# A change to a kernel

A Trainium2 kernel in raw Bass. Each change is traced through the code before it is run; then its result is given, and at the end why.

## The inputs

From the reference program:

~~~python
kernel_name = 'mk_recurrent_d1_jaxref_r8_e8dd9a'
~~~

The reference program's inputs, by name, type and shape:

~~~text
L0_attn_x: float32 [2, 2048, 128]
L0_attn_time_decay: float32 [16, 1]
L0_attn_time_first: float32 [16, 1]
L0_attn_time_mix: float32 [1, 1, 128]
L0_attn_Wk: float32 [128, 128]
L0_attn_Wv: float32 [128, 128]
L0_attn_Wr: float32 [128, 128]
L0_attn_Wo: float32 [128, 128]
L0_ffn_Wg: float32 [128, 8]
L0_ffn_bg: float32 [8]
L0_ffn_W1: float32 [8, 128, 512]
L0_ffn_b1: float32 [8, 512]
L0_ffn_W2: float32 [8, 512, 128]
L0_ffn_b2: float32 [8, 128]
~~~

## The kernel

This version passes the check below. Parts that the changes do not touch are left out, as marked.

~~~python
from contextlib import ExitStack
import concourse.bass as bass
from concourse import mybir
F32 = mybir.dt.float32
BF16 = mybir.dt.bfloat16
F16 = mybir.dt.float16
I32 = mybir.dt.int32
ALU = mybir.AluOpType
ACT = mybir.ActivationFunctionType
AX = mybir.AxisListType
P = 128
BATCH, T = 2, 2048
TOK = BATCH * T
NT = TOK // P
BLK = 512
TPB = BLK // P
NB = TOK // BLK
NBB = NB // BATCH
HEADS = 16
HEAD = P // HEADS
E = 8
HID = 512
HC = HID // P
RING = 4
NS = -(-(NT + E - 1) // RING) * RING
TURNS = NS // RING
SPARE = NS * P
STAT = 6
LN_EPS = 1e-5
K_EPS = 1e-16
K_CLAMP = 60.0
TAYLOR = 9
SMALL_DECAY = 0.5
BR = 3 * E
class Steps:
    def __init__(self, eng, sem):
        self.eng, self.sem, self.n = eng, sem, 0
    def link(self, ins):
        ins.then_inc(self.sem, 1)
        self.n = self.n + 1
        self.eng.wait_ge(self.sem, self.n)
def mixture_kernel(nc, x, time_decay, time_first, time_mix, Wk, Wv, Wr, Wo, Wg, bg, W1, b1, W2, b2, out):
    ctx = ExitStack()
    with ctx:
        def sb(name, shape, dt=F32):
            return ctx.enter_context(nc.sbuf_tensor(name, shape, dt))
        def bank(name):
            return ctx.enter_context(nc.psum_tensor(name, [P, BLK], F32))
        def sem(name):
            return ctx.enter_context(nc.semaphore(name))
        xn_rows = nc.dram_tensor("xn_rows", [TOK, P], F32).ap()
        g_rows = nc.dram_tensor("g_rows", [TOK + SPARE, P], F32).ap()
        x_sb = sb("x_sb", [P, NT, P])
# ... lines 54 to 57 left out
        kT = sb("kT", [P, TOK])
        vT = sb("vT", [P, TOK])
        rT = sb("rT", [P, TOK])
        g_sb = kT[:, :].rearrange("p (n d) -> p n d", d=P)
# ... lines 62 to 67 left out
        bias_nat = sb("bias_nat", [P, (E * HID + E * P) // P])
        bias_r = sb("bias_r", [P, 2, (E * HID + E * P) // P])
        bias_part = sb("bias_part", [P, 3, (E * HID + E * P) // P], BF16)
        bias_mat = sb("bias_mat", [BR, HID + P], BF16)
        tmix = sb("tmix", [P, 1])
        omt = sb("omt", [P, 1])
        tdec = sb("tdec", [P, 1])
        tfir = sb("tfir", [P, 1])
        dec = sb("dec", [P, 1])
        small = sb("small", [P, 1])
        large = sb("large", [P, 1])
        ydec = sb("ydec", [P, 1])
        minus_over_n = sb("minus_over_n", [P, TAYLOR])
        ytab = sb("ytab", [P, TAYLOR])
        ser = sb("ser", [P, 1])
        a_exp = sb("a_exp", [P, 1])
# ... lines 84 to 87 left out
        ones = sb("ones", [P, P], BF16)
        keep = sb("keep", [P, NB])
        stats = sb("stats", [P, NT, STAT])
# ... lines 91 to 99 left out
        first = sb("first", [P, E])
# ... lines 101 to 114 left out
        pos_i = sb("pos_i", [P, 3, NT], I32)
        hi_f = sb("hi_f", [P, NT])
        lo_f = sb("lo_f", [P, NT])
        iota_s = sb("iota_s", [P, NS])
        padrow = sb("padrow", [P, NS])
        iota_h = sb("iota_h", [P, P], F16)
        tokc = sb("tokc", [P, NT])
        ohlo = sb("ohlo", [P, NT, P], F16)
        ohhi = sb("ohhi", [P, 2, NT, NS], F16)
        inv = sb("inv", [P, 2, NS])
        gidx_f = sb("gidx_f", [P, NS])
        pad_f = sb("pad_f", [P, 2, NS])
        gidx = sb("gidx", [P, NS], I32)
# ... lines 128 to 142 left out
        gout = [sb(f"gout{j}", [P, P]) for j in range(RING)]
        zk = sb("zk", [P, BLK + 1])
        zkv = sb("zkv", [P, BLK + 1])
        ohhi_f = ohhi[:, :, :, :].rearrange("p a n s -> p (a n s)").bitcast(F32)
        hidT = [ohhi_f[:, m * HID:(m + 1) * HID] for m in range(2)]
        rw = sb("rw", [P, BLK])
        ohlo_f = ohlo[:, :, :].rearrange("p n s -> p (n s)").bitcast(F32)
        den, rden, num, signum = (ohlo_f[:, m * BLK:(m + 1) * BLK] for m in range(4))
        psX, psH0, psH1, psT0, psT1, psY, psS, psG = [bank(f"ps{i}") for i in range(8)]
        psH, psT = [psH0, psH1], [psT0, psT1]
        psXg, psYe = [psX, psT0], [psY, psT1]
        ld_x = [sem("ld_x0"), sem("ld_x1")]
        ld_proj = sem("ld_proj")
        ld_small = sem("ld_small")
        ld_w1 = sem("ld_w1")
        ld_w2 = sem("ld_w2")
        bias_rows_in = sem("bias_rows_in")
        consts = sem("consts")
        pool_step = sem("pool_step")
        dve_step = sem("dve_step")
        act_step = sem("act_step")
        bias_split = sem("bias_split")
        dec_ready = sem("dec_ready")
        omt_ready = sem("omt_ready")
        wT_ps = sem("wT_ps")
        wT_ready = sem("wT_ready")
        var_ready = sem("var_ready")
# ... lines 170 to 178 left out
        gates = sem("gates")
        oh_ready = sem("oh_ready")
        prefix_ready = sem("prefix_ready")
        onehots = sem("onehots")
        inv_ps = sem("inv_ps")
        idx_ready = sem("idx_ready")
        experts_ready = sem("experts_ready")
        kvr_ps = [sem("k_ps"), sem("v_ps"), sem("r_ps")]
        kvr_out = [sem("k_out"), sem("v_out"), sem("r_out")]
        gidx_staged = sem("gidx_staged")
        sidx_staged = sem("sidx_staged")
        gathered = [sem(f"gathered{j}") for j in range(RING)]
        scattered = [sem(f"scattered{j}") for j in range(RING)]
# ... lines 192 to 198 left out
        g_ready = sem("g_ready")
        sig_ready = sem("sig_ready")
        k_capped = sem("k_capped")
# ... lines 202 to 204 left out
        rw_ready = sem("rw_ready")
        s_ps = sem("s_ps")
        s_ready = sem("s_ready")
        g_loaded = [sem("g_loaded0"), sem("g_loaded1")]
        prod_ready = sem("prod_ready")
        out_pool = sem("out_pool")
        out_dve = sem("out_dve")
        stored = sem("stored")
        NCONST = 15
        x_v = x.rearrange("b (n p) d -> p (b n) d", p=P)
        out_v = out.rearrange("b (n p) d -> p (b n) d", p=P)
        xn_v = xn_rows.rearrange("(n p) d -> p n d", p=P)
        g_v = g_rows[0:TOK, :].rearrange("(n p) d -> p n d", p=P)
        HALF = NT // 2
        block = ctx.enter_context(nc.Block())
        @block.sync
        def _(sp):
            for b in range(BATCH):
                sp.dma_start(x_sb[:, b * HALF:(b + 1) * HALF, :],
                             x_v[:, b * HALF:(b + 1) * HALF, :]).then_inc(ld_x[b], 16)
            sp.wait_ge(ld_small, 16 * 7)
            sp.wait_ge(ld_proj, 16 * 4)
            sp.dma_start(w1[:, :, :], W1.rearrange("e d h -> d e h")).then_inc(ld_w1, 16)
            sp.dma_start(w2[:, :, :], W2.rearrange("e (c p) d -> p (e c) d", p=P)).then_inc(ld_w2, 16)
            sp.wait_ge(bias_split, 1)
            n1 = E * HID // P
            for j in range(3):
                rows = bias_mat[j * E:(j + 1) * E, :]
                sp.dma_start(rows[:, 0:HID].rearrange("e (p c) -> e p c", c=n1),
                             bias_part[:, j, 0:n1]).then_inc(bias_rows_in, 16)
                sp.dma_start(rows[:, HID:].rearrange("e (p c) -> e p c", c=E),
                             bias_part[:, j, n1:]).then_inc(bias_rows_in, 16)
            for b in range(BATCH):
                sp.wait_ge(xn_pool, NBB * (b + 1))
                sp.wait_ge(xn_dve, NBB * (b + 1))
                sp.dma_start(xn_v[:, b * HALF:(b + 1) * HALF, :],
                             xn_sb[:, b * HALF:(b + 1) * HALF, :]).then_inc(xn_stored, 16)
            for j in range(RING):
                sp.wait_ge(scattered[j], 16 * TURNS)
            sp.wait_ge(rw_ready, NB)
            for b in range(BATCH):
                sp.dma_start(g_sb[:, b * HALF:(b + 1) * HALF, :],
                             g_v[:, b * HALF:(b + 1) * HALF, :]).then_inc(g_loaded[b], 16)
            for c in range(NB):
                if c % 2:
                    sp.wait_ge(out_pool, c // 2 + 1)
                else:
                    sp.wait_ge(out_dve, c // 2 + 1)
                sp.dma_start(out_v[:, c * TPB:(c + 1) * TPB, :],
                             g_sb[:, c * TPB:(c + 1) * TPB, :]).then_inc(stored, 16)
            sp.wait_ge(stored, 16 * NB)
        @block.gpsimd
        def _(pool):
# ... lines 258 to 277 left out
            g.iota(iota_h[:, :], pattern=[[1, P]], base=0, channel_multiplier=0,
                   allow_small_or_imprecise_dtypes=True).then_inc(consts, 1)
            g.iota(iota_s[:, :], pattern=[[1, NS]], base=0, channel_multiplier=0,
                   allow_small_or_imprecise_dtypes=True).then_inc(consts, 1)
            g.iota(tokc[:, :], pattern=[[P, NT]], base=-TOK // 2, channel_multiplier=1,
                   allow_small_or_imprecise_dtypes=True).then_inc(consts, 1)
            g.iota(padrow[:, :], pattern=[[P, NS]], base=TOK, channel_multiplier=1,
                   allow_small_or_imprecise_dtypes=True).then_inc(consts, 1)
            g.iota(row_i[:, 0:1], pattern=[[0, 1]], base=0, channel_multiplier=1).then_inc(consts, 1)
            g.memset(zk[:, :], 0.0)
            g.memset(zkv[:, :], 0.0).then_inc(consts, 1)
            pool.wait_ge(ln_ready, 1)
            for k in range(NB):
                for j in range(2):
                    n = k * TPB + j
                    last = g.tensor_scalar(xn_sb[:, n, :], x_sb[:, n, :], rstd[:, n:n + 1], nbias[:, n:n + 1],
                                           ALU.mult, ALU.add)
                last.then_inc(xn_pool, 1)
            def counted(count):
                return count if isinstance(count, int) else pool.compute_val(count)
            def stage_gather(i, j):
                pool.wait_ge(xgT_ps, i * RING + (j + 2))
                g.tensor_copy(gi[:, j:j + 2], gidx[:, bass.ds((i + 1) * RING + j, 2)]).then_inc(gidx_staged, 1)
            def gather(i, j):
                staged = counted(i * 2 + (j // 2 + 1))
# ... lines 303 to 306 left out
            def stage_scatter(i, j):
                if not isinstance(i, int) or i:
                    pool.wait_ge(scattered[j], i * 16)
                    pool.wait_ge(scattered[j + 1], i * 16)
                g.tensor_copy(si[:, j:j + 2], sidx[:, bass.ds(i * RING + j, 2)]).then_inc(sidx_staged, 1)
            def scatter(i, j):
                gated = counted(i * RING + (j + 1))
                staged = counted(i * 2 + (j // 2 + 1))
                pool.wait_ge(idx_ready, 1)
                pool.wait_ge(g_ready, gated)
                pool.wait_ge(sidx_staged, staged)
                g.indirect_dma_start(g_rows, bass.IndirectOffsetOnAxis(si[:, j:j + 1], 0), gout[j][:, :],
                                     None).then_inc(scattered[j], 16)
            pool.wait_ge(idx_ready, 1)
            pool.wait_ge(xn_stored, 16 * BATCH)
            g.tensor_copy(gi[:, :], gidx[:, 0:RING]).then_inc(pool_step, 1)
            pool.wait_ge(pool_step, step.n + 1)
            for j in range(RING):
                g.indirect_dma_start(xg[j][:, :], None, xn_rows,
                                     bass.IndirectOffsetOnAxis(gi[:, j:j + 1], 0)).then_inc(gathered[j], 16)
            def turn(i, first=False, last=False):
                for j in range(RING):
                    if j % 2 == 0:
                        if not last:
                            stage_gather(i, j)
                        if j == 2:
                            stage_scatter(i, 0)
                        elif not first:
                            stage_scatter(i - 1, 2)
                    if not last:
                        gather(i, j)
                    if j >= 2:
                        scatter(i, j - 2)
                    elif not first:
                        scatter(i - 1, j + 2)
            turn(0, first=True)
            turn(1)
            with pool.Fori(2, TURNS - 1) as i:
                turn(i)
            turn(TURNS - 1, last=True)
            stage_scatter(TURNS - 1, 2)
            for j in range(2, RING):
                scatter(TURNS - 1, j)
            for c in range(1, NB, 2):
                pool.wait_ge(prod_ready, c + 1)
                g.tensor_tensor(g_sb[:, c * TPB:(c + 1) * TPB, :], g_sb[:, c * TPB:(c + 1) * TPB, :],
                                x_sb[:, c * TPB:(c + 1) * TPB, :], ALU.add).then_inc(out_pool, 1)
        @block.vector
        def _(dve):
            v = nc.vector
            step = Steps(dve, dve_step)
            for b in range(BATCH):
                dve.wait_ge(ld_x[b], 16)
                for n in range(b * HALF, (b + 1) * HALF):
                    last = v.bn_stats(stats[:, n, :], x_sb[:, n, :])
            step.link(last)
            dve.wait_ge(ld_small, 16 * 7)
            dve.wait_ge(consts, NCONST)
            v.tensor_scalar(omt[:, :], tmix[:, :], -1.0, 1.0, ALU.mult, ALU.add).then_inc(omt_ready, 1)
            step.link(v.tensor_copy(bias_part[:, 0, :], bias_nat[:, :]))
            step.link(v.tensor_tensor(bias_r[:, 0, :], bias_nat[:, :], bias_part[:, 0, :], ALU.subtract))
            step.link(v.tensor_copy(bias_part[:, 1, :], bias_r[:, 0, :]))
            step.link(v.tensor_tensor(bias_r[:, 1, :], bias_r[:, 0, :], bias_part[:, 1, :], ALU.subtract))
            v.tensor_copy(bias_part[:, 2, :], bias_r[:, 1, :]).then_inc(bias_split, 1)
            dve.wait_ge(dec_ready, 1)
            step.link(v.tensor_scalar(ydec[:, :], dec[:, :], SMALL_DECAY, None, ALU.min))
            v.tensor_scalar(small[:, :], dec[:, :], SMALL_DECAY, None, ALU.is_le)
            step.link(v.tensor_scalar(ytab[:, :], minus_over_n[:, :], ydec[:, 0:1], None, ALU.mult))
            v.tensor_scalar(large[:, :], small[:, :], -1.0, 1.0, ALU.mult, ALU.add)
            step.link(v.tensor_scalar(ser[:, :], ytab[:, TAYLOR - 1:TAYLOR], 1.0, None, ALU.add))
            for n in range(TAYLOR - 1, 0, -1):
                step.link(v.tensor_scalar(ser[:, :], ser[:, :], ytab[:, n - 1:n], 1.0, ALU.mult, ALU.add))
            step.link(v.tensor_tensor(ser[:, :], ser[:, :], small[:, :], ALU.mult))
            step.link(v.scalar_tensor_tensor(out=a[:, :], in0=a_exp[:, :], scalar=large[:, 0:1],
                                             in1=ser[:, :], op0=ALU.mult, op1=ALU.add))
            v.tensor_tensor(msum[:, :], stats[:, :, 1], stats[:, :, 4], ALU.add)
            step.link(v.tensor_tensor(mdif[:, :], stats[:, :, 1], stats[:, :, 4], ALU.subtract))
            v.tensor_tensor(var[:, :], stats[:, :, 2], stats[:, :, 5], ALU.add)
# ... lines 385 to 409 left out
            for k in range(NB):
                for j in range(2, TPB):
                    n = k * TPB + j
                    last = v.tensor_scalar(xn_sb[:, n, :], x_sb[:, n, :], rstd[:, n:n + 1], nbias[:, n:n + 1],
                                           ALU.mult, ALU.add)
                last.then_inc(xn_dve, 1)
                if k >= 2:
                    if k == 2:
                        dve.wait_ge(omt_ready, 1)
                    mix_shifted(k - 2)
            mix_shifted(NB - 2)
            mix_shifted(NB - 1)
            dve.wait_ge(gates, NB)
            gate_ps = psG[:, 0:NT * E].rearrange("p (n e) -> p n e", e=E)
            step.link(v.tensor_tensor(logit[:, :, :], gate_ps, bgb[:, :].unsqueeze(1).to_broadcast([P, NT, E]),
# ... lines 425 to 436 left out
            EN = E * NT
# ... lines 438 to 453 left out
            v.tensor_scalar(pos_i[:, 1, :], pos_i[:, 0, :], 7, None, ALU.logical_shift_right)
            step.link(v.tensor_scalar(pos_i[:, 2, :], pos_i[:, 0, :], P - 1, None, ALU.bitwise_and))
            v.tensor_copy(hi_f[:, :], pos_i[:, 1, :])
            step.link(v.tensor_copy(lo_f[:, :], pos_i[:, 2, :]))
            step.link(v.tensor_tensor(ohhi[:, 1, :, :], iota_s[:, :].unsqueeze(1).to_broadcast([P, NT, NS]),
                                      hi_f[:, :].unsqueeze(2).to_broadcast([P, NT, NS]), ALU.is_equal))
            v.tensor_tensor(ohhi[:, 0, :, :], ohhi[:, 1, :, :],
                            tokc[:, :].unsqueeze(2).to_broadcast([P, NT, NS]), ALU.mult)
            for n in range(NT):
                last = v.tensor_scalar(ohlo[:, n, :], iota_h[:, :], lo_f[:, n:n + 1], None, ALU.is_equal)
            last.then_inc(onehots, 1)
            step.link(v.tensor_tensor(ecmp[:, :, :], iota_s[:, :].unsqueeze(2).to_broadcast([P, NS, E]),
                                      end_t[:, :].unsqueeze(1).to_broadcast([P, NS, E]), ALU.is_ge))
            step.link(v.tensor_reduce(esum[:, :], ecmp[:, :, :], AX.X, ALU.add))
            step.link(v.tensor_scalar(row_i[:, 1:2], row_i[:, 0:1], E - 1, None, ALU.bitwise_and))
            step.link(v.tensor_copy(row_e[:, :], row_i[:, 1:2]))
            v.tensor_scalar(sel[:, :], esum[0:BR, :], float(E - 1), row_e[:, 0:1], ALU.min, ALU.is_equal)
            v.tensor_scalar(etab[:, :], esum[:, :], float(E - 1), None, ALU.min).then_inc(experts_ready, 1)
            def cap_keys(b):
                dve.wait_ge(kvr_out[0], NBB * (b + 1))
                v.tensor_scalar(kT[:, b * T:(b + 1) * T], kT[:, b * T:(b + 1) * T], K_CLAMP, None,
                                ALU.min).then_inc(k_capped, 1)
            cap_keys(0)
            dve.wait_ge(inv_ps, 1)
            step.link(v.tensor_copy(inv[:, :, :].rearrange("p a s -> p (a s)"), psG[:, 0:2 * NS]))
            step.link(v.scalar_tensor_tensor(out=gidx_f[:, :], in0=inv[:, 1, :], scalar=float(TOK // 2),
                                             in1=inv[:, 0, :], op0=ALU.mult, op1=ALU.add))
            v.tensor_copy(gidx[:, :], gidx_f[:, :])
            step.link(v.tensor_tensor(pad_f[:, 0, :], inv[:, 1, :], padrow[:, :], ALU.mult))
            step.link(v.tensor_tensor(pad_f[:, 1, :], padrow[:, :], pad_f[:, 0, :], ALU.subtract))
            v.tensor_tensor(sidx[:, :], pad_f[:, 1, :], gidx_f[:, :], ALU.add).then_inc(idx_ready, 1)
            cap_keys(1)
            def gate_rows(i, j, reused):
                dve.wait_ge(sgm_ready, i * RING + (j + 1))
                if reused:
                    dve.wait_ge(scattered[j], i * 16)
                v.tensor_tensor(gout[j][:, :], psYe[j % 2][:, 0:P], sgm[j % 2][:, :],
                                ALU.mult).then_inc(g_ready, 1)
            def select_expert(i, j):
                return v.tensor_copy(sel_t[j][:, :], sel[:, bass.ds(i * RING + j, 1)].to_broadcast([BR, P]))
# ... lines 494 to 525 left out
            LOOP_STEPS = 6
            done = [0]
            step0 = step.n
            def turn(i, first=False, last=False, attends=False):
                done[0] = 0
                for j in range(RING):
                    if attends:
                        attend(i, j)
                    if j < RING - 2:
                        if not first or j:
                            select_expert(i, j + 2)
                    elif not last:
                        select_expert(i + 1, j - 2)
                    if j:
                        gate_rows(i, j - 1, reused=not first)
                    elif not first:
                        gate_rows(i - 1, RING - 1, reused=not isinstance(i, int) or i > 1)
# ... lines 543 to 545 left out
            turn(0, first=True)
            dve.wait_ge(k_ready, BATCH)
            dve.wait_ge(kvr_out[1], NB)
            turn(1, attends=True)
            with dve.Fori(2, TURNS - 1) as i:
                turn(i, attends=True)
            turn(TURNS - 1, last=True)
            gate_rows(TURNS - 1, RING - 1, reused=True)
            dve.wait_ge(s_ready, NB)
            for c in range(NB):
                if c % NBB == 0:
                    dve.wait_ge(g_loaded[c // NBB], 16)
                cols = slice(c * TPB, (c + 1) * TPB)
                v.tensor_tensor(g_sb[:, cols, :], g_sb[:, cols, :], s_sb[:, cols, :],
                                ALU.mult).then_inc(prod_ready, 1)
                if c % 2 == 0:
                    dve.wait_ge(prod_ready, c + 1)
                    v.tensor_tensor(g_sb[:, cols, :], g_sb[:, cols, :], x_sb[:, cols, :],
                                    ALU.add).then_inc(out_dve, 1)
        @block.scalar
        def _(act):
# ... lines 567 to 587 left out
            for k in range(NB):
                b, c = divmod(k, NBB)
                act.wait_ge(xnT_ps, k + 1)
                s.copy(xnT[:, b, 1 + c * BLK:1 + (c + 1) * BLK], psT[k % 2][:, :]).then_inc(xnT_ready, 1)
                s.mul(xmT[:, k * BLK:(k + 1) * BLK], psT[k % 2][:, :], tmix[:, 0:1]).then_inc(mixed_a, 1)
            def kvr(k):
                here = bass.ds(k * BLK, BLK)
                for t, (dst, ps) in enumerate(((kT, psH0), (vT, psH1), (rT, psY))):
                    act.wait_ge(kvr_ps[t], k + 1)
                    s.copy(dst[:, here], ps[:, :]).then_inc(kvr_out[t], 1)
            with act.Fori(0, NB) as k:
                kvr(k)
            def exp_k(b):
                act.wait_ge(k_capped, b + 1)
                s.activation(kT[:, b * T:(b + 1) * T], kT[:, b * T:(b + 1) * T], ACT.Exp).then_inc(k_ready, 1)
            def expert(i, j):
                return act.value_load(etab[0:1, bass.ds(i * RING + j, 1)], min_val=0, max_val=E - 1)
            def copy_w1(i, j):
                e = expert(i, j)
                s.copy(w1e[j % 2][:, :], w1[:, bass.ds(e, 1), :].rearrange("p o h -> p (o h)"))
            def copy_xgT(i, j):
                act.wait_ge(xgT_ps, i * RING + (j + 1))
                s.copy(xgT[j % 2][:, :], psXg[j % 2][:, 0:P]).then_inc(layer1_in, 1)
            def copy_w2(i, j):
                e = expert(i, j)
                s.copy(w2e[j % 2][:, :], w2[:, bass.ds(e * HC, HC), :].rearrange("p c d -> p (c d)"))
            def relu(i, j):
                act.wait_ge(hid_ps, i * RING + (j + 1))
                s.activation(hidT[j % 2][:, :], psH[j % 2][:, :], ACT.Relu).then_inc(hid_ready, 1)
            def sigmoid_y(i, j):
                act.wait_ge(y_ps, i * RING + (j + 1))
                if not isinstance(i, int) or i * RING + j >= 2:
                    act.wait_ge(g_ready, i * RING + (j - 1))
                s.activation(sgm[j % 2][:, :], psYe[j % 2][:, 0:P], ACT.Sigmoid).then_inc(sgm_ready, 1)
            def copy_s(i):
                act.wait_ge(s_ps, i - 1)
                s.copy(s_sb[:, bass.ds((i - 2) * TPB, TPB), :], psS[:, :].rearrange("p (n d) -> p n d", d=P)
                       ).then_inc(s_ready, 1)
            def turn(i, first=False, last=False, attends=False, projects=False):
                for j in range(RING):
                    if j < RING - 1:
                        copy_xgT(i, j + 1)
                    elif not last:
                        copy_xgT(i + 1, 0)
                    relu(i, j)
                    if j < RING - 2:
                        copy_w1(i, j + 2)
                    elif not last:
                        copy_w1(i + 1, j - 2)
                    if attends and j == 0:
                        here = bass.ds((i - 1) * BLK, BLK)
                        s.activation(rT[:, here], rT[:, here], ACT.Sigmoid).then_inc(sig_ready, 1)
                    if attends and j == 1:
                        act.wait_ge(den_ready, i)
                        s.activation(den[:, :], den[:, :], ACT.Copy, bias=K_EPS).then_inc(den_eps, 1)
                    if projects and j == 2:
                        copy_s(i)
                    if j:
                        sigmoid_y(i, j - 1)
                    elif not first:
                        sigmoid_y(i - 1, RING - 1)
                    if j < RING - 1:
                        copy_w2(i, j + 1)
                    elif not last:
                        copy_w2(i + 1, 0)
            act.wait_ge(experts_ready, 1)
            act.wait_ge(ld_w1, 16)
            exp_k(0)
            act.wait_ge(inv_ps, 1)
            copy_w1(0, 0)
            copy_xgT(0, 0)
            copy_w1(0, 1)
            act.wait_ge(ld_w2, 16)
            copy_w2(0, 0)
            exp_k(1)
            turn(0, first=True)
            act.wait_ge(kvr_out[2], NB)
            act.wait_ge(xn_stored, 16 * BATCH)
            turn(1, attends=True)
            with act.Fori(2, TURNS - 1) as i:
                turn(i, attends=True, projects=True)
            turn(TURNS - 1, last=True, projects=True)
            sigmoid_y(TURNS - 1, RING - 1)
        @block.tensor
        def _(pe):
            t = nc.tensor
            pe.wait_ge(consts, NCONST)
            pe.wait_ge(ld_proj, 16 * 4)
            for m in range(4):
                last = t.transpose(psX[:, m * P:(m + 1) * P], wnat[:, m, :], ident[:, :])
            last.then_inc(wT_ps, 1)
            def logits(k):
                b, c = divmod(k, NBB)
                pe.wait_ge(xnT_ready, k + 1)
                for j in range(TPB):
                    n = k * TPB + j
                    c0 = 1 + c * BLK + j * P
                    last = t.matmul(psG[:, n * E:(n + 1) * E], xnT[:, b, c0:c0 + P], wg[:, :],
                                    start=True, stop=True)
                last.then_inc(gates, 1)
# ... lines 688 to 701 left out
            def kvr(k, first=False):
                pe.wait_ge(xm_ready, k + 1)
                for m, ps in enumerate((psH0, psH1, psY)):
                    if not first:
                        pe.wait_ge(kvr_out[m], k)
                    t.matmul(ps[:, :], wT[:, m, :], xmT[:, bass.ds(k * BLK, BLK)],
                             start=True, stop=True).then_inc(kvr_ps[m], 1)
            def prefix():
                pe.wait_ge(oh_ready, 1)
                EN = E * NT
                ohf = oh[:, :, :].rearrange("p e n -> p (e n)")
                t.matmul(psS[:, 0:EN], upper[:, :], ohf, start=True, stop=True)
                t.matmul(psS[:, EN:2 * EN], ones[:, :], ohf, start=True, stop=True).then_inc(prefix_ready, 1)
            kvr(0, first=True)
            prefix()
            with pe.Fori(1, NB - 2) as k:
                kvr(k)
            pe.wait_ge(onehots, 1)
            for n in range(NT):
                last = t.matmul(psG[:, 0:2 * NS].rearrange("p (a s) -> p a s", a=2), ohlo[:, n, :],
                                ohhi[:, :, n, :], start=(n == 0), stop=(n == NT - 1))
            last.then_inc(inv_ps, 1)
            for k in range(NB - 2, NB):
                kvr(k)
            def transpose_rows(i, j):
                pe.wait_ge(gathered[j], (i + 1) * 16)
                t.transpose(psXg[j % 2][:, 0:P], xg[j][:, :], ident[:, :]).then_inc(xgT_ps, 1)
            def layer1(i, j):
# ... lines 730 to 740 left out
            def layer2(i, j):
                pe.wait_ge(hid_ready, i * RING + (j + 1))
                for c in range(HC):
                    cols = slice(c * P, (c + 1) * P)
                    t.matmul(psYe[j % 2][:, 0:P], hidT[j % 2][:, cols], w2e[j % 2][:, cols],
                             start=(c == 0), stop=False)
                t.matmul(psYe[j % 2][:, 0:P], sel_t[j][:, :], bias_mat[:, HID:],
                         start=False, stop=True).then_inc(y_ps, 1)
            def project(i):
                pe.wait_ge(rw_ready, i - 1)
                if not isinstance(i, int) or i > 2:
                    pe.wait_ge(s_ready, i - 2)
                for j in range(TPB):
                    last = t.matmul(psS[:, j * P:(j + 1) * P], rw[:, j * P:(j + 1) * P], wT[:, 3, :],
                                    start=True, stop=True)
                last.then_inc(s_ps, 1)
            def turn(i, first=False, last=False, projects=False):
                for j in range(RING):
                    if j < RING - 1:
                        transpose_rows(i, j + 1)
                    elif not last:
                        transpose_rows(i + 1, 0)
                    layer1(i, j)
                    if j:
                        layer2(i, j - 1)
                    elif not first:
                        layer2(i - 1, RING - 1)
                    if projects and j == 1:
                        project(i)
# ... lines 770 to 776 left out
            with pe.Fori(3, TURNS - 1) as i:
                turn(i, projects=True)
            turn(TURNS - 1, last=True, projects=True)
            pe.wait_ge(g_ready, NS - 2)
            layer2(TURNS - 1, RING - 1)
_INS = ['L0_attn_x', 'L0_attn_time_decay', 'L0_attn_time_first', 'L0_attn_time_mix', 'L0_attn_Wk', 'L0_attn_Wv',
        'L0_attn_Wr', 'L0_attn_Wo', 'L0_ffn_Wg', 'L0_ffn_bg', 'L0_ffn_W1', 'L0_ffn_b1', 'L0_ffn_W2', 'L0_ffn_b2']
def kernel(**inputs):
    import numpy as _np
    import concourse.bacc as _bacc
    from concourse import mybir as _mybir
    from concourse.bass_utils import run_bass_kernel_spmd as _run
    nc = _bacc.Bacc("TRN2", target_bir_lowering=False, num_devices=1)
    arrays, args = {}, []
    for name in _INS:
        arr = _np.ascontiguousarray(inputs[name])
        arrays[f"in_{name}"] = arr
        args.append(nc.dram_tensor(f"in_{name}", arr.shape, _mybir.dt.from_np(arr.dtype), kind="ExternalInput").ap())
    args.append(nc.dram_tensor("out_x", (BATCH, T, P), F32, kind="ExternalOutput").ap())
    mixture_kernel(nc, *args)
    r = _run(nc, [arrays], core_ids=[0])
    return r.results[0]["out_x"]
~~~

## The check

Each version is built for the chip and then run in the instruction-level simulator with its race detector on. The run must end, and the outputs must be finite and agree with the reference within bounds. A version can fail by a data race, a semaphore race, a deadlock, NaN or inf, wrong values, a read of memory that it has not written, or a refusal by the build. The simulator fills memory that was never written with NaN and refuses most reads of bytes that still belong to an earlier tile.

## Change 1, to the kernel above

~~~diff
--- before.py
+++ after.py
@@ -22,13 +22,17 @@
 HID = 512
 HC = HID // P
 RING = 4
-NS = -(-(NT + E - 1) // RING) * RING
-TURNS = NS // RING
+SLOTS = NT + E - 1
+TURNS = -(-SLOTS // RING)
+LAST = SLOTS - (TURNS - 1) * RING
+NS = TURNS * RING
 SPARE = NS * P
+XLOADS = 4
 STAT = 6
 LN_EPS = 1e-5
 K_EPS = 1e-16
 K_CLAMP = 60.0
+WARM_UP = 14
 TAYLOR = 9
 SMALL_DECAY = 0.5
 BR = 3 * E
@@ -120,8 +124,10 @@
         iota_h = sb("iota_h", [P, P], F16)
         tokc = sb("tokc", [P, NT])
         ohlo = sb("ohlo", [P, NT, P], F16)
-        ohhi = sb("ohhi", [P, 2, NT, NS], F16)
-        inv = sb("inv", [P, 2, NS])
+        ohhi = sb("ohhi", [P, 2 * NT, NS], F16)
+        inv = sb("inv", [P, NS])
+        upper_half = sb("upper_half", [P, NS])
+        presence = sb("presence", [P, NS])
         gidx_f = sb("gidx_f", [P, NS])
         pad_f = sb("pad_f", [P, 2, NS])
         gidx = sb("gidx", [P, NS], I32)
@@ -143,7 +149,7 @@
         gout = [sb(f"gout{j}", [P, P]) for j in range(RING)]
         zk = sb("zk", [P, BLK + 1])
         zkv = sb("zkv", [P, BLK + 1])
-        ohhi_f = ohhi[:, :, :, :].rearrange("p a n s -> p (a n s)").bitcast(F32)
+        ohhi_f = ohhi[:, :, :].rearrange("p n s -> p (n s)").bitcast(F32)
         hidT = [ohhi_f[:, m * HID:(m + 1) * HID] for m in range(2)]
         rw = sb("rw", [P, BLK])
         ohlo_f = ohlo[:, :, :].rearrange("p n s -> p (n s)").bitcast(F32)
@@ -151,7 +157,7 @@
         psX, psH0, psH1, psT0, psT1, psY, psS, psG = [bank(f"ps{i}") for i in range(8)]
         psH, psT = [psH0, psH1], [psT0, psT1]
         psXg, psYe = [psX, psT0], [psY, psT1]
-        ld_x = [sem("ld_x0"), sem("ld_x1")]
+        ld_x = [sem(f"ld_x{j}") for j in range(XLOADS)]
         ld_proj = sem("ld_proj")
         ld_small = sem("ld_small")
         ld_w1 = sem("ld_w1")
@@ -163,6 +169,7 @@
         act_step = sem("act_step")
         bias_split = sem("bias_split")
         dec_ready = sem("dec_ready")
+        decay_ready = sem("decay_ready")
         omt_ready = sem("omt_ready")
         wT_ps = sem("wT_ps")
         wT_ready = sem("wT_ready")
@@ -179,8 +186,11 @@
         gates = sem("gates")
         oh_ready = sem("oh_ready")
         prefix_ready = sem("prefix_ready")
+        slots_ready = sem("slots_ready")
         onehots = sem("onehots")
+        hi_onehots = sem("hi_onehots")
         inv_ps = sem("inv_ps")
+        gidx_ready = sem("gidx_ready")
         idx_ready = sem("idx_ready")
         experts_ready = sem("experts_ready")
         kvr_ps = [sem("k_ps"), sem("v_ps"), sem("r_ps")]
@@ -205,12 +215,13 @@
         rw_ready = sem("rw_ready")
         s_ps = sem("s_ps")
         s_ready = sem("s_ready")
-        g_loaded = [sem("g_loaded0"), sem("g_loaded1")]
+        g_loaded = [sem(f"g_loaded{j}") for j in range(NBB)]
         prod_ready = sem("prod_ready")
         out_pool = sem("out_pool")
         out_dve = sem("out_dve")
         stored = sem("stored")
-        NCONST = 15
+        NCONST_TOKC = 12
+        NCONST = 16
         x_v = x.rearrange("b (n p) d -> p (b n) d", p=P)
         out_v = out.rearrange("b (n p) d -> p (b n) d", p=P)
         xn_v = xn_rows.rearrange("(n p) d -> p n d", p=P)
@@ -219,9 +230,9 @@
         block = ctx.enter_context(nc.Block())
         @block.sync
         def _(sp):
-            for b in range(BATCH):
-                sp.dma_start(x_sb[:, b * HALF:(b + 1) * HALF, :],
-                             x_v[:, b * HALF:(b + 1) * HALF, :]).then_inc(ld_x[b], 16)
+            for j in range(XLOADS):
+                tiles = slice(j * NT // XLOADS, (j + 1) * NT // XLOADS)
+                sp.dma_start(x_sb[:, tiles, :], x_v[:, tiles, :]).then_inc(ld_x[j], 16)
             sp.wait_ge(ld_small, 16 * 7)
             sp.wait_ge(ld_proj, 16 * 4)
             sp.dma_start(w1[:, :, :], W1.rearrange("e d h -> d e h")).then_inc(ld_w1, 16)
@@ -240,11 +251,11 @@
                 sp.dma_start(xn_v[:, b * HALF:(b + 1) * HALF, :],
                              xn_sb[:, b * HALF:(b + 1) * HALF, :]).then_inc(xn_stored, 16)
             for j in range(RING):
-                sp.wait_ge(scattered[j], 16 * TURNS)
+                sp.wait_ge(scattered[j], 16 * (TURNS if j < LAST else TURNS - 1))
             sp.wait_ge(rw_ready, NB)
-            for b in range(BATCH):
-                sp.dma_start(g_sb[:, b * HALF:(b + 1) * HALF, :],
-                             g_v[:, b * HALF:(b + 1) * HALF, :]).then_inc(g_loaded[b], 16)
+            for j in range(NBB):
+                tiles = slice(2 * j * TPB, 2 * (j + 1) * TPB)
+                sp.dma_start(g_sb[:, tiles, :], g_v[:, tiles, :]).then_inc(g_loaded[j], 16)
             for c in range(NB):
                 if c % 2:
                     sp.wait_ge(out_pool, c // 2 + 1)
@@ -281,11 +292,30 @@
                    allow_small_or_imprecise_dtypes=True).then_inc(consts, 1)
             g.iota(tokc[:, :], pattern=[[P, NT]], base=-TOK // 2, channel_multiplier=1,
                    allow_small_or_imprecise_dtypes=True).then_inc(consts, 1)
+            pool.wait_ge(consts, NCONST_TOKC)
+            g.tensor_scalar(tokc[:, NT // 2:], tokc[:, NT // 2:], 1.0, None, ALU.add).then_inc(consts, 1)
             g.iota(padrow[:, :], pattern=[[P, NS]], base=TOK, channel_multiplier=1,
                    allow_small_or_imprecise_dtypes=True).then_inc(consts, 1)
             g.iota(row_i[:, 0:1], pattern=[[0, 1]], base=0, channel_multiplier=1).then_inc(consts, 1)
             g.memset(zk[:, :], 0.0)
             g.memset(zkv[:, :], 0.0).then_inc(consts, 1)
+            pool.wait_ge(ld_small, 16 * 7)
+            step.link(g.tensor_copy(bias_part[:, 0, :], bias_nat[:, :]))
+            step.link(g.tensor_tensor(bias_r[:, 0, :], bias_nat[:, :], bias_part[:, 0, :], ALU.subtract))
+            step.link(g.tensor_copy(bias_part[:, 1, :], bias_r[:, 0, :]))
+            step.link(g.tensor_tensor(bias_r[:, 1, :], bias_r[:, 0, :], bias_part[:, 1, :], ALU.subtract))
+            g.tensor_copy(bias_part[:, 2, :], bias_r[:, 1, :]).then_inc(bias_split, 1)
+            pool.wait_ge(dec_ready, 1)
+            step.link(g.tensor_scalar(ydec[:, :], dec[:, :], SMALL_DECAY, None, ALU.min))
+            g.tensor_scalar(small[:, :], dec[:, :], SMALL_DECAY, None, ALU.is_le)
+            step.link(g.tensor_scalar(ytab[:, :], minus_over_n[:, :], ydec[:, 0:1], None, ALU.mult))
+            g.tensor_scalar(large[:, :], small[:, :], -1.0, 1.0, ALU.mult, ALU.add)
+            step.link(g.tensor_scalar(ser[:, :], ytab[:, TAYLOR - 1:TAYLOR], 1.0, None, ALU.add))
+            for n in range(TAYLOR - 1, 0, -1):
+                step.link(g.tensor_scalar(ser[:, :], ser[:, :], ytab[:, n - 1:n], 1.0, ALU.mult, ALU.add))
+            g.tensor_tensor(ser[:, :], ser[:, :], small[:, :], ALU.mult)
+            step.link(g.tensor_tensor(a_exp[:, :], a_exp[:, :], large[:, :], ALU.mult))
+            g.tensor_tensor(a[:, :], a_exp[:, :], ser[:, :], ALU.add).then_inc(decay_ready, 1)
             pool.wait_ge(ln_ready, 1)
             for k in range(NB):
                 for j in range(2):
@@ -293,6 +323,15 @@
                     last = g.tensor_scalar(xn_sb[:, n, :], x_sb[:, n, :], rstd[:, n:n + 1], nbias[:, n:n + 1],
                                            ALU.mult, ALU.add)
                 last.then_inc(xn_pool, 1)
+            pool.wait_ge(slots_ready, 1)
+            step.link(g.tensor_tensor(ohhi[:, NT:, :], iota_s[:, :].unsqueeze(1).to_broadcast([P, NT, NS]),
+                                      hi_f[:, :].unsqueeze(2).to_broadcast([P, NT, NS]), ALU.subtract))
+            g.tensor_scalar(ohhi[:, 0:NT, :], ohhi[:, NT:, :], 0.0, None, ALU.is_equal).then_inc(hi_onehots, 1)
+            def cap_keys(b):
+                pool.wait_ge(kvr_out[0], NBB * (b + 1))
+                g.tensor_scalar(kT[:, b * T:(b + 1) * T], kT[:, b * T:(b + 1) * T], K_CLAMP, None,
+                                ALU.min).then_inc(k_capped, 1)
+            cap_keys(0)
             def counted(count):
                 return count if isinstance(count, int) else pool.compute_val(count)
             def stage_gather(i, j):
@@ -317,7 +356,7 @@
                 pool.wait_ge(sidx_staged, staged)
                 g.indirect_dma_start(g_rows, bass.IndirectOffsetOnAxis(si[:, j:j + 1], 0), gout[j][:, :],
                                      None).then_inc(scattered[j], 16)
-            pool.wait_ge(idx_ready, 1)
+            pool.wait_ge(gidx_ready, 1)
             pool.wait_ge(xn_stored, 16 * BATCH)
             g.tensor_copy(gi[:, :], gidx[:, 0:RING]).then_inc(pool_step, 1)
             pool.wait_ge(pool_step, step.n + 1)
@@ -325,7 +364,7 @@
                 g.indirect_dma_start(xg[j][:, :], None, xn_rows,
                                      bass.IndirectOffsetOnAxis(gi[:, j:j + 1], 0)).then_inc(gathered[j], 16)
             def turn(i, first=False, last=False):
-                for j in range(RING):
+                for j in range(LAST if last else RING):
                     if j % 2 == 0:
                         if not last:
                             stage_gather(i, j)
@@ -339,14 +378,16 @@
                         scatter(i, j - 2)
                     elif not first:
                         scatter(i - 1, j + 2)
+            cap_keys(1)
             turn(0, first=True)
             turn(1)
             with pool.Fori(2, TURNS - 1) as i:
                 turn(i)
             turn(TURNS - 1, last=True)
             stage_scatter(TURNS - 1, 2)
-            for j in range(2, RING):
+            for j in range(LAST - 2, LAST):
                 scatter(TURNS - 1, j)
+            pool.wait_ge(gathered[RING - 1], 16 * TURNS)
             for c in range(1, NB, 2):
                 pool.wait_ge(prod_ready, c + 1)
                 g.tensor_tensor(g_sb[:, c * TPB:(c + 1) * TPB, :], g_sb[:, c * TPB:(c + 1) * TPB, :],
@@ -355,30 +396,11 @@
         def _(dve):
             v = nc.vector
             step = Steps(dve, dve_step)
-            for b in range(BATCH):
-                dve.wait_ge(ld_x[b], 16)
-                for n in range(b * HALF, (b + 1) * HALF):
-                    last = v.bn_stats(stats[:, n, :], x_sb[:, n, :])
+            for n in range(NT):
+                if n % (NT // XLOADS) == 0:
+                    dve.wait_ge(ld_x[n // (NT // XLOADS)], 16)
+                last = v.bn_stats(stats[:, n, :], x_sb[:, n, :])
             step.link(last)
-            dve.wait_ge(ld_small, 16 * 7)
-            dve.wait_ge(consts, NCONST)
-            v.tensor_scalar(omt[:, :], tmix[:, :], -1.0, 1.0, ALU.mult, ALU.add).then_inc(omt_ready, 1)
-            step.link(v.tensor_copy(bias_part[:, 0, :], bias_nat[:, :]))
-            step.link(v.tensor_tensor(bias_r[:, 0, :], bias_nat[:, :], bias_part[:, 0, :], ALU.subtract))
-            step.link(v.tensor_copy(bias_part[:, 1, :], bias_r[:, 0, :]))
-            step.link(v.tensor_tensor(bias_r[:, 1, :], bias_r[:, 0, :], bias_part[:, 1, :], ALU.subtract))
-            v.tensor_copy(bias_part[:, 2, :], bias_r[:, 1, :]).then_inc(bias_split, 1)
-            dve.wait_ge(dec_ready, 1)
-            step.link(v.tensor_scalar(ydec[:, :], dec[:, :], SMALL_DECAY, None, ALU.min))
-            v.tensor_scalar(small[:, :], dec[:, :], SMALL_DECAY, None, ALU.is_le)
-            step.link(v.tensor_scalar(ytab[:, :], minus_over_n[:, :], ydec[:, 0:1], None, ALU.mult))
-            v.tensor_scalar(large[:, :], small[:, :], -1.0, 1.0, ALU.mult, ALU.add)
-            step.link(v.tensor_scalar(ser[:, :], ytab[:, TAYLOR - 1:TAYLOR], 1.0, None, ALU.add))
-            for n in range(TAYLOR - 1, 0, -1):
-                step.link(v.tensor_scalar(ser[:, :], ser[:, :], ytab[:, n - 1:n], 1.0, ALU.mult, ALU.add))
-            step.link(v.tensor_tensor(ser[:, :], ser[:, :], small[:, :], ALU.mult))
-            step.link(v.scalar_tensor_tensor(out=a[:, :], in0=a_exp[:, :], scalar=large[:, 0:1],
-                                             in1=ser[:, :], op0=ALU.mult, op1=ALU.add))
             v.tensor_tensor(msum[:, :], stats[:, :, 1], stats[:, :, 4], ALU.add)
             step.link(v.tensor_tensor(mdif[:, :], stats[:, :, 1], stats[:, :, 4], ALU.subtract))
             v.tensor_tensor(var[:, :], stats[:, :, 2], stats[:, :, 5], ALU.add)
@@ -413,6 +435,9 @@
                     last = v.tensor_scalar(xn_sb[:, n, :], x_sb[:, n, :], rstd[:, n:n + 1], nbias[:, n:n + 1],
                                            ALU.mult, ALU.add)
                 last.then_inc(xn_dve, 1)
+                if k == 1:
+                    dve.wait_ge(ld_small, 16 * 7)
+                    v.tensor_scalar(omt[:, :], tmix[:, :], -1.0, 1.0, ALU.mult, ALU.add).then_inc(omt_ready, 1)
                 if k >= 2:
                     if k == 2:
                         dve.wait_ge(omt_ready, 1)
@@ -454,14 +479,13 @@
             v.tensor_scalar(pos_i[:, 1, :], pos_i[:, 0, :], 7, None, ALU.logical_shift_right)
             step.link(v.tensor_scalar(pos_i[:, 2, :], pos_i[:, 0, :], P - 1, None, ALU.bitwise_and))
             v.tensor_copy(hi_f[:, :], pos_i[:, 1, :])
-            step.link(v.tensor_copy(lo_f[:, :], pos_i[:, 2, :]))
-            step.link(v.tensor_tensor(ohhi[:, 1, :, :], iota_s[:, :].unsqueeze(1).to_broadcast([P, NT, NS]),
-                                      hi_f[:, :].unsqueeze(2).to_broadcast([P, NT, NS]), ALU.is_equal))
-            v.tensor_tensor(ohhi[:, 0, :, :], ohhi[:, 1, :, :],
-                            tokc[:, :].unsqueeze(2).to_broadcast([P, NT, NS]), ALU.mult)
+            v.tensor_copy(lo_f[:, :], pos_i[:, 2, :]).then_inc(slots_ready, 1)
+            dve.wait_ge(slots_ready, 1)
             for n in range(NT):
-                last = v.tensor_scalar(ohlo[:, n, :], iota_h[:, :], lo_f[:, n:n + 1], None, ALU.is_equal)
-            last.then_inc(onehots, 1)
+                last = v.tensor_scalar(ohlo[:, n, :], iota_h[:, :], lo_f[:, n:n + 1], tokc[:, n:n + 1],
+                                       ALU.is_equal, ALU.mult)
+                if n % TPB == TPB - 1:
+                    last.then_inc(onehots, 1)
             step.link(v.tensor_tensor(ecmp[:, :, :], iota_s[:, :].unsqueeze(2).to_broadcast([P, NS, E]),
                                       end_t[:, :].unsqueeze(1).to_broadcast([P, NS, E]), ALU.is_ge))
             step.link(v.tensor_reduce(esum[:, :], ecmp[:, :, :], AX.X, ALU.add))
@@ -469,20 +493,16 @@
             step.link(v.tensor_copy(row_e[:, :], row_i[:, 1:2]))
             v.tensor_scalar(sel[:, :], esum[0:BR, :], float(E - 1), row_e[:, 0:1], ALU.min, ALU.is_equal)
             v.tensor_scalar(etab[:, :], esum[:, :], float(E - 1), None, ALU.min).then_inc(experts_ready, 1)
-            def cap_keys(b):
-                dve.wait_ge(kvr_out[0], NBB * (b + 1))
-                v.tensor_scalar(kT[:, b * T:(b + 1) * T], kT[:, b * T:(b + 1) * T], K_CLAMP, None,
-                                ALU.min).then_inc(k_capped, 1)
-            cap_keys(0)
             dve.wait_ge(inv_ps, 1)
-            step.link(v.tensor_copy(inv[:, :, :].rearrange("p a s -> p (a s)"), psG[:, 0:2 * NS]))
-            step.link(v.scalar_tensor_tensor(out=gidx_f[:, :], in0=inv[:, 1, :], scalar=float(TOK // 2),
-                                             in1=inv[:, 0, :], op0=ALU.mult, op1=ALU.add))
-            v.tensor_copy(gidx[:, :], gidx_f[:, :])
-            step.link(v.tensor_tensor(pad_f[:, 0, :], inv[:, 1, :], padrow[:, :], ALU.mult))
-            step.link(v.tensor_tensor(pad_f[:, 1, :], padrow[:, :], pad_f[:, 0, :], ALU.subtract))
+            step.link(v.tensor_copy(inv[:, :], psG[:, 0:NS]))
+            v.tensor_scalar(upper_half[:, :], inv[:, :], 0.0, None, ALU.is_gt)
+            v.tensor_scalar(pad_f[:, 0, :], inv[:, :], 0.0, None, ALU.is_equal)
+            step.link(v.tensor_scalar(presence[:, :], inv[:, :], 0.0, float(TOK // 2), ALU.not_equal, ALU.mult))
+            step.link(v.tensor_tensor(gidx_f[:, :], inv[:, :], upper_half[:, :], ALU.subtract))
+            step.link(v.tensor_tensor(gidx_f[:, :], gidx_f[:, :], presence[:, :], ALU.add))
+            v.tensor_copy(gidx[:, :], gidx_f[:, :]).then_inc(gidx_ready, 1)
+            step.link(v.tensor_tensor(pad_f[:, 1, :], padrow[:, :], pad_f[:, 0, :], ALU.mult))
             v.tensor_tensor(sidx[:, :], pad_f[:, 1, :], gidx_f[:, :], ALU.add).then_inc(idx_ready, 1)
-            cap_keys(1)
             def gate_rows(i, j, reused):
                 dve.wait_ge(sgm_ready, i * RING + (j + 1))
                 if reused:
@@ -528,10 +548,10 @@
             step0 = step.n
             def turn(i, first=False, last=False, attends=False):
                 done[0] = 0
-                for j in range(RING):
+                for j in range(LAST if last else RING):
                     if attends:
                         attend(i, j)
-                    if j < RING - 2:
+                    if j < (LAST if last else RING) - 2:
                         if not first or j:
                             select_expert(i, j + 2)
                     elif not last:
@@ -546,15 +566,16 @@
             turn(0, first=True)
             dve.wait_ge(k_ready, BATCH)
             dve.wait_ge(kvr_out[1], NB)
+            dve.wait_ge(decay_ready, 1)
             turn(1, attends=True)
             with dve.Fori(2, TURNS - 1) as i:
                 turn(i, attends=True)
             turn(TURNS - 1, last=True)
-            gate_rows(TURNS - 1, RING - 1, reused=True)
+            gate_rows(TURNS - 1, LAST - 1, reused=True)
             dve.wait_ge(s_ready, NB)
             for c in range(NB):
-                if c % NBB == 0:
-                    dve.wait_ge(g_loaded[c // NBB], 16)
+                if c % 2 == 0:
+                    dve.wait_ge(g_loaded[c // 2], 16)
                 cols = slice(c * TPB, (c + 1) * TPB)
                 v.tensor_tensor(g_sb[:, cols, :], g_sb[:, cols, :], s_sb[:, cols, :],
                                 ALU.mult).then_inc(prod_ready, 1)
@@ -595,7 +616,7 @@
                 for t, (dst, ps) in enumerate(((kT, psH0), (vT, psH1), (rT, psY))):
                     act.wait_ge(kvr_ps[t], k + 1)
                     s.copy(dst[:, here], ps[:, :]).then_inc(kvr_out[t], 1)
-            with act.Fori(0, NB) as k:
+            with act.Fori(0, NB - 2) as k:
                 kvr(k)
             def exp_k(b):
                 act.wait_ge(k_capped, b + 1)
@@ -624,16 +645,19 @@
                 s.copy(s_sb[:, bass.ds((i - 2) * TPB, TPB), :], psS[:, :].rearrange("p (n d) -> p n d", d=P)
                        ).then_inc(s_ready, 1)
             def turn(i, first=False, last=False, attends=False, projects=False):
-                for j in range(RING):
-                    if j < RING - 1:
+                tiles = LAST if last else RING
+                for j in range(tiles):
+                    if j < tiles - 1:
                         copy_xgT(i, j + 1)
                     elif not last:
                         copy_xgT(i + 1, 0)
                     relu(i, j)
-                    if j < RING - 2:
+                    if j < tiles - 2:
                         copy_w1(i, j + 2)
                     elif not last:
                         copy_w1(i + 1, j - 2)
+                    if first and j == 0:
+                        exp_k(1)
                     if attends and j == 0:
                         here = bass.ds((i - 1) * BLK, BLK)
                         s.activation(rT[:, here], rT[:, here], ACT.Sigmoid).then_inc(sig_ready, 1)
@@ -646,20 +670,21 @@
                         sigmoid_y(i, j - 1)
                     elif not first:
                         sigmoid_y(i - 1, RING - 1)
-                    if j < RING - 1:
+                    if j < tiles - 1:
                         copy_w2(i, j + 1)
                     elif not last:
                         copy_w2(i + 1, 0)
+            exp_k(0)
             act.wait_ge(experts_ready, 1)
             act.wait_ge(ld_w1, 16)
-            exp_k(0)
-            act.wait_ge(inv_ps, 1)
             copy_w1(0, 0)
+            for k in range(NB - 2, NB):
+                kvr(k)
             copy_xgT(0, 0)
             copy_w1(0, 1)
             act.wait_ge(ld_w2, 16)
             copy_w2(0, 0)
-            exp_k(1)
+            act.wait_ge(inv_ps, 1)
             turn(0, first=True)
             act.wait_ge(kvr_out[2], NB)
             act.wait_ge(xn_stored, 16 * BATCH)
@@ -667,7 +692,7 @@
             with act.Fori(2, TURNS - 1) as i:
                 turn(i, attends=True, projects=True)
             turn(TURNS - 1, last=True, projects=True)
-            sigmoid_y(TURNS - 1, RING - 1)
+            sigmoid_y(TURNS - 1, LAST - 1)
         @block.tensor
         def _(pe):
             t = nc.tensor
@@ -676,6 +701,8 @@
             for m in range(4):
                 last = t.transpose(psX[:, m * P:(m + 1) * P], wnat[:, m, :], ident[:, :])
             last.then_inc(wT_ps, 1)
+            for m in range(WARM_UP):
+                t.matmul(psS[:, :], ones[:, :], ones[:, 0:1].to_broadcast([P, BLK]), start=True, stop=True)
             def logits(k):
                 b, c = divmod(k, NBB)
                 pe.wait_ge(xnT_ready, k + 1)
@@ -716,10 +743,11 @@
             prefix()
             with pe.Fori(1, NB - 2) as k:
                 kvr(k)
-            pe.wait_ge(onehots, 1)
+            pe.wait_ge(hi_onehots, 1)
             for n in range(NT):
-                last = t.matmul(psG[:, 0:2 * NS].rearrange("p (a s) -> p a s", a=2), ohlo[:, n, :],
-                                ohhi[:, :, n, :], start=(n == 0), stop=(n == NT - 1))
+                if n % TPB == 0:
+                    pe.wait_ge(onehots, n // TPB + 1)
+                last = t.matmul(psG[:, 0:NS], ohlo[:, n, :], ohhi[:, n, :], start=(n == 0), stop=(n == NT - 1))
             last.then_inc(inv_ps, 1)
             for k in range(NB - 2, NB):
                 kvr(k)
@@ -755,8 +783,9 @@
                                     start=True, stop=True)
                 last.then_inc(s_ps, 1)
             def turn(i, first=False, last=False, projects=False):
-                for j in range(RING):
-                    if j < RING - 1:
+                tiles = LAST if last else RING
+                for j in range(tiles):
+                    if j < tiles - 1:
                         transpose_rows(i, j + 1)
                     elif not last:
                         transpose_rows(i + 1, 0)
@@ -777,8 +806,8 @@
             with pe.Fori(3, TURNS - 1) as i:
                 turn(i, projects=True)
             turn(TURNS - 1, last=True, projects=True)
-            pe.wait_ge(g_ready, NS - 2)
-            layer2(TURNS - 1, RING - 1)
+            pe.wait_ge(g_ready, SLOTS - 2)
+            layer2(TURNS - 1, LAST - 1)
 _INS = ['L0_attn_x', 'L0_attn_time_decay', 'L0_attn_time_first', 'L0_attn_time_mix', 'L0_attn_Wk', 'L0_attn_Wv',
         'L0_attn_Wr', 'L0_attn_Wo', 'L0_ffn_Wg', 'L0_ffn_bg', 'L0_ffn_W1', 'L0_ffn_b1', 'L0_ffn_W2', 'L0_ffn_b2']
 def kernel(**inputs):
~~~

### Trace

1. Hunks, in order.
- Constants: SLOTS = 39, TURNS = 10, LAST = 39 − 36 = 3, NS = 40 (as before), XLOADS, WARM_UP.
- Buffers: `ohhi` loses a dim, `inv` is halved, `upper_half` and `presence` are new.
- Semaphores: four `ld_x`, four `g_loaded`, `decay_ready`, `slots_ready`, `hi_onehots`, `gidx_ready`; NCONST 16.
- sync: x in four loads, `scattered` counts by LAST, g in four loads.
- gpsimd: `tokc` +1, bias split, decay series, `ohhi`, `cap_keys`, `gidx_ready` in place of `idx_ready`, short last turn.
- vector: setup block and its waits removed, `omt` moved, new `ohlo`, new decode, short last turn.
- scalar: kvr split, `exp_k` and `inv_ps` moved, short last turn.
- tensor: warm-up into psS, one-column inverse, short last turn.

2. x loads: slices of 8 tiles; DVE waits at n = 0, 8, 16, 24 on `ld_x[n // 8]`. Pool and the tail reach x_sb through `ln_ready` and later. Each load has its own semaphore, so no partial count can mislead.

3. Consts. After `tokc` the old code incremented three times (padrow, row_i, zkv), so `tokc` was 15 − 3 = 12, which equals NCONST_TOKC. The added op makes 13 and the last 16, matching NCONST. Earlier increments are in left-out lines; the count fits.

4. Removed `dve.wait_ge(consts, NCONST)`: who orders DVE's reads of iota_h, iota_s, tokc, padrow and row_i? They follow `dve.wait_ge(gates, NB)`; `gates` comes from PE, which began with `pe.wait_ge(consts, NCONST)`. mix_shifted is left out; its mixing inputs come from ACT's `mixed_a`, which follows `xnT_ps`, again behind PE's wait. `omt` reads `tmix` after its own `ld_small` wait. The use at k = 2 has `omt_ready`.

5. Pool setup. Bias parts are linked one by one, and `bias_split` releases sync. In the series, `small` is unlinked, but the linked `ytab` follows before `large` reads it; `large` precedes the linked `ser`; `ser * small` precedes the linked `a_exp * large`. The last op writes `a` and increments `decay_ready`, which DVE waits on before turn(1, attends=True). Each op stays in its own partitions, so the Trainium skill's warning about Q7 cores reading other cores' partitions is not triggered. `a_exp` is read behind `dec_ready`, the wait that DVE used. The algebra is the old one. ACT supplied `dec_ready` before DVE had produced any variance, so no cycle arises.

6. One-hots. DVE writes hi_f, lo_f, increments `slots_ready`; Pool waits for 1. `ohhi[:, NT:, :]` receives iota_s − hi_f, [P, 32, 40], small integers exact in F16; the linked op finishes, then the `is_equal` 0 goes to `ohhi[:, 0:NT, :]`. `ohlo` takes two F32 pointer scalars, which share a dtype as required. `onehots` rises at n = 3, 7, …, 31, to 8; PE waits for n // 4 + 1 at n = 0, 4, …, 28, so 1 to 8, after `hi_onehots`. PE's overwrite of psG follows DVE's gate read through `onehots`.

7. Values. `tokc` is t − 2048 for the lower half (−2048 to −1) and t − 2047 for the upper (1 to 2048); all integers up to 2048 are exact in F16. No token encodes 0. Decode: lower, inv − 0 + 2048 = t; upper, inv − 1 + 2048 = t; empty slot, 0 with pad 1, so sidx = padrow. `upper_half` and `pad_f[:, 0, :]` precede the linked `presence`, so the consumers follow them. Both in-place gidx_f steps are linked.

8. Pool now starts on `gidx_ready`: can `stage_scatter(0, 0)` read `sidx` early? It has no wait of its own, since i is 0, and it runs before the first `scatter`, which has the `idx_ready` wait. Before it, `stage_gather(0, 2)` waits for xgT_ps ≥ 4, that is, transpose(0, 3). PE issues that after layer2(0, 0), which reads `sel_t[0]`. `select_expert` is defined, and so called, after DVE's sidx write. Its wait is in left-out layer1 lines, but any chain that makes sel_t[0] good for layer2(0, 0) starts after the sidx write on DVE's FIFO and ends on PE ahead of transpose(0, 3). The read is ordered by that chain.

9. Last turn, Pool. j = 0: stage_scatter(8, 2), scatter(8, 2); j = 1: scatter(8, 3); j = 2: stage_scatter(9, 0), scatter(9, 0). Then stage_scatter(9, 2) waits scattered[2] and [3] ≥ 144; scattered[3] has had 9 scatters, exactly 144. scatter(9, 1) needs staged 19, scatter(9, 2) needs 20 and g_ready 39. Sync wants 160 for j < 3 and 144 for j = 3. All met. Slot 39 is gathered but never consumed; 39 slots are the worst case, 32 + 7. `gathered[3]` reaches 1 + 9 = 10 increments, meeting 160.

10. Last turn, the rest. PE: transposes (9, 1), (9, 2); layer1 of (9, 0) to (9, 2); layer2 (8, 3), (9, 0), (9, 1); then g_ready ≥ 37, covering gate (9, 0), the previous user of psY, before layer2(9, 2). ACT: relu 0 to 2, copy_w1(9, 2), copy_w2(9, 1) and (9, 2), copy_s(9), sigmoid through (9, 2). DVE: select_expert(9, 2) at j = 0, gates (8, 3), (9, 0), (9, 1), then (9, 2). `project` at j = 1 and `copy_s` at j = 2 still run, eight in all.

11. Deadlock around kvr. ACT does kvr 0 to 5, then exp_k(0), which needs Pool's cap_keys(0), which needs kvr_out[0] ≥ 4: met, with `slots_ready` independent of kvr 6 and 7. `experts_ready` follows DVE's one-hots. PE does the inverse, then kvr 6 needs kvr_out ≥ 6: met. ACT kvr 6 and 7 precede copy_xgT(0, 0). cap_keys(1) needs 8, supplied there; exp_k(1) inside turn 0 then has k_capped 2. k_ready reaches 2 before DVE's turn(1). While cap_keys(0) writes kT chunks 0 to 3, ACT writes chunks 4 and 5: disjoint.

12. ACT's `inv_ps` wait is now later. copy_w1(0, 0) runs earlier, into w1e, whose allocation is left out; the printed aliases of ohhi are only hidT, written by relu after the wait. copy_xgT(0, 0) is behind a transpose that PE issues after the inverse.

13. Warm-up: bf16 `ones` after the consts wait, N = 512, one whole bank psS, start=True; prefix overwrites it on the same engine with start=True, and PE lands matmuls in issue order. Nobody reads psS between. A step-0 moving operand only repeats an element.

14. g loads: tiles 8j to 8j + 8 and waits at c = 0, 2, 4, 6 on `g_loaded[c // 2]`; Pool's odd chunks follow `prod_ready`. Sync still waits rw_ready NB before overwriting kT. SBUF grows by about 160 bytes per partition.

15. Weighing: no fault found on any printed path. The riskiest new access is stage_scatter(0, 0)'s read of `sidx` without a direct wait, closed by `pool.wait_ge(xgT_ps, i * RING + (j + 2))` through PE's sel_t dependency. Residual doubt lies in left-out lines for w1e and layer1. The forecast is a pass.

Verdict before the run: it passes the check (chance of passing: 82 in 100).

### Result

The version passed the check.

## Why change 1 passed

A near version deadlocked:

~~~text
DeadlockException: Deadlock detected!
simulate(): machine quiescent with 21 timeline(s) still parked — deadlock:
  core 0 I-2258: parked on SemWait { wait: SyncWait { sync_type: semaphore, id: 97, ant_name: Some("barrier_Pool_Activation_PE_DVE_SP_release"), wait_mode: sem_ge_imm, wait_value: Some(1), wait_reg: None }, receive_overhead_ns: 4 }
  core 0 I-2260: parked on SemWait { wait: SyncWait { sync_type: semaphore, id: 97, ant_name: Some("barrier_Pool_Activation_PE_DVE_SP_release"), wait_mode: sem_ge_imm, wait_value: Some(1), wait_reg: None }, receive_overhead_ns: 12 }
[cut]
~~~

From that version to this one:

~~~diff
--- before.py
+++ after.py
@@ -386,5 +386,5 @@
             turn(TURNS - 1, last=True)
             stage_scatter(TURNS - 1, 2)
-            for j in range(LAST - 1, LAST):
+            for j in range(LAST - 2, LAST):
                 scatter(TURNS - 1, j)
             pool.wait_ge(gathered[RING - 1], 16 * TURNS)
~~~

One place where the shortened last turn could have broken is its scatter tail. SLOTS is 39, so TURNS is 10 and LAST is 3. Sync waits for `16 * (TURNS if j < LAST else TURNS - 1)`: 160 on `scattered[0]`, `[1]` and `[2]`, 144 on `scattered[3]`.

The last Pool `turn` runs j = 0, 1, 2. It issues `scatter(8, 2)`, `scatter(8, 3)` and `scatter(9, 0)`. The tail `for j in range(LAST - 2, LAST)` adds `scatter(9, 1)` and `scatter(9, 2)`. Each of the first three semaphores thus gets ten increments of 16, and the fourth gets nine.

In the near version `range(LAST - 1, LAST)` yields only j = 2, so `scatter(9, 1)` is never issued. `scattered[1]` ends at 144 and sync's wait for 160 cannot be met. Sync then never issues the g loads, DVE stays on `g_loaded[0]`, and Pool stays on `prod_ready`. The printed parks are at the release of a barrier naming all five engines; likely they are engines that had finished their own work. The printed part of the message does not name `scattered[1]`; the count from the code does.

The deciding rule comes from the code: the increments issued must reach the count that is waited for.

The trace in hindsight. The forecast was right. Step 9 decided it: it walked the last Pool turn and the tail and matched 160 and 144 to the scatters issued, the very count that the near version breaks.

No step's conclusion proves false here. Step 7 misnames one thing: of the two linked gidx_f steps only the second works in place, since the first writes `gidx_f` from `inv` and `upper_half`.

Step 8 rests on left-out lines for how `sel_t[0]` is made ready for PE, and step 12 on the left-out allocation of w1e. Steps 4 and 5 also lean on unprinted lines, for mix_shifted and the source of `dec_ready`. The pass shows no fault met in the simulator at these places, without printing the lines that order them. A run on a chip is not run.

To carry over. When a loop's last turn is shortened, list the indices issued by the turn and by its drain loop, then compare each semaphore's increments with the final wait, as for `scattered[j]` here.
